# A change to a kernel

A Trainium2 kernel in Tile for eight cores. Each change is traced through the code before it is run; then its result is given, and at the end why.

## The inputs

From the reference program:

~~~python
kernel_name = 'mk_audio_tower_d1_tok_audfeat1024_r4_dab1db'
~~~

The reference program's inputs, by name, type and shape, before any split over the cores:

~~~text
x: bfloat16 [16, 128, 750]
L0_tok_W: bfloat16 [256, 128]
L0_tok_b: bfloat16 [256]
L0_attn_Wd: bfloat16 [2, 256, 64]
L0_attn_bd: bfloat16 [2, 64]
L0_attn_Wi: bfloat16 [2, 256, 64]
L0_attn_bi: bfloat16 [2, 64]
L0_attn_A_log: bfloat16 [2, 64]
L0_attn_Wo: bfloat16 [2, 64, 256]
L0_attn_bo: bfloat16 [2, 256]
L0_attn_Ws: bfloat16 [2, 64, 256]
L0_attn_bs: bfloat16 [2, 256]
L0_attn_gamma: bfloat16 [256]
L0_attn_beta: bfloat16 [256]
L0_ffn_router_w: bfloat16 [16, 256]
L0_ffn_correction_bias: bfloat16 [16]
L0_ffn_gate_w: bfloat16 [16, 256, 64]
L0_ffn_up_w: bfloat16 [16, 256, 64]
L0_ffn_down_w: bfloat16 [16, 64, 256]
L0_ffn_shared_gate_w: bfloat16 [512, 256]
L0_ffn_shared_up_w: bfloat16 [512, 256]
L0_ffn_shared_down_w: bfloat16 [256, 512]
~~~

## The kernel

This version passes the check below.

~~~python
import numpy as np
import ml_dtypes
import concourse.tile as tile
from contextlib import ExitStack
from concourse import mybir
from concourse.replica_groups import get_cc_xor_peer_info
BF = mybir.dt.bfloat16
F32 = mybir.dt.float32
AF = mybir.ActivationFunctionType
ALU = mybir.AluOpType
AX = mybir.AxisListType
NT = 12
P = 125
T = 750
EPS = 1e-5
CAP = 30.0
def input_shard_spec():
    return {"x": (("core_a", "core_b", "hbm"), None, None)}
def _bf(a):
    return np.ascontiguousarray(a.astype(ml_dtypes.bfloat16))
def _ewma_consts():
    a = 0.9
    s = np.arange(T)[:, None]
    t = np.arange(T)[None, :]
    d = np.abs(t - s).astype(np.float64)
    wf = np.where(s == 0, 1.0, 0.1) * np.where(t >= s, a ** d, 0.0)
    wb = np.where(s == T - 1, 1.0, 0.1) * np.where(t <= s, a ** d, 0.0)
    K = 0.5 * (wf + wb)
    k0 = np.stack([K[P * i:P * i + P, P * i:P * i + P] for i in (0, 1, 5)], axis=1)
    V = np.zeros((P, 6, 12))
    C = np.zeros((12, T))
    p = np.arange(P)
    for m in range(6):
        vf = 0.05 * a ** (P - 1 - p)
        vb = 0.05 * a ** p
        if m == 0:
            vf[0] *= 10.0
        if m == 5:
            vb[-1] *= 10.0
        V[:, m, m] = vf
        V[:, m, 6 + m] = vb
        for i in range(6):
            if i > m:
                C[m, P * i:P * i + P] = a ** (p + 1 + P * (i - m - 1))
            if i < m:
                C[6 + m, P * i:P * i + P] = a ** (P - p + P * (m - i - 1))
    return k0, V, C
def _blobs():
    k0, V, C = _ewma_consts()
    ident = np.eye(128)
    cen = (np.eye(256) - 1.0 / 256).reshape(2, 128, 256).transpose(1, 0, 2).reshape(128, 512)
    pad = lambda z: np.concatenate([z, np.zeros((128 - z.shape[0], z.shape[1]))], 0)
    ones = np.full((128, 64), 1.0 / 256)
    a = np.concatenate([pad(k0.reshape(P, 375)), pad(V.reshape(P, 72))], 1)
    sel = np.zeros((5, 256))
    sel[[0, 2, 4], 64] = 1.0
    sel[[0, 2, 4], 128 + 0] = 1.0
    b = np.concatenate([cen, ones, pad(sel)], 1)
    lt = np.zeros((4, 4))
    for g in range(4):
        lt[g, :g] = -1e-38
    r = np.tile(lt.reshape(1, 16), (128, 1)).astype(np.float32)
    return _bf(ident), _bf(a), _bf(C), _bf(b), r
def kernel(tc, ins, outs):
    nc = tc.nc
    out = outs[0]
    cI, cA, cC, cB, cR = _blobs()
    dI = nc.inline_tensor(cI, name="cblob_i")
    dA = nc.inline_tensor(cA, name="cblob_a")
    dC = nc.inline_tensor(cC, name="cblob_c")
    dB = nc.inline_tensor(cB, name="cblob_b")
    dR = nc.inline_tensor(cR, name="cblob_r")
    V, S, G, PE = nc.vector, nc.scalar, nc.gpsimd, nc.tensor
    EN = mybir.EngineType
    with ExitStack() as es:
        wp = es.enter_context(tc.sbuf_pool(name="w", bufs=1))
        wf = es.enter_context(tc.sbuf_pool(name="wf", bufs=4))
        pp = es.enter_context(tc.psum_pool(name="ps", bufs=8))
        es.enter_context(tc.manual_schedule(engines={EN.PE, EN.Activation, EN.DVE, EN.Pool, EN.SP}))
        wks = ExitStack()
        wk = wks.enter_context(tc.sbuf_pool(name="wk", bufs=2))
        def sb(shape, dt=BF, name=None):
            return wp.tile(shape, dt, name=name)
        def ps(shape=(128, 512), dt=F32):
            return pp.tile(list(shape), dt, tag="ps", name="ps")
        wt = sb([128, 512], name="wt")
        V.memset(wt[:], 0.0)
        xs = sb([128, 2, T], name="xs")
        ident_t = sb([128, 128], name="ident")
        nc.scalar.dma_start(out=ident_t[:], in_=dI[:, :])
        nc.sync.dma_start(out=xs[:, 0, :], in_=ins["x"][0, :, :])
        A = sb([128, 447], name="A")
        nc.scalar.dma_start(out=A[:], in_=dA[:, :])
        nc.sync.dma_start(out=xs[:, 1, :], in_=ins["x"][1, :, :])
        W = sb([128, 2, 128], name="W")
        nc.scalar.dma_start(out=W[:], in_=ins["L0_tok_W"].rearrange("(k p) c -> p k c", p=128))
        S.preload_act_table_set("natural_log_exp_and_others")
        B = sb([128, 832], name="B")
        nc.sync.dma_start(out=B[:], in_=dB[:, :])
        Cc = sb([12, T], name="Cc")
        nc.gpsimd.dma_start(out=Cc[:], in_=dC[:, :])
        R5 = sb([5, 256], name="R5")
        nc.gpsimd.dma_start(out=R5[0:1, :], in_=ins["L0_tok_b"][None, :])
        nc.gpsimd.dma_start(out=R5[1:3, :], in_=ins["L0_attn_bo"][:, :])
        nc.gpsimd.dma_start(out=R5[3:5, :], in_=ins["L0_attn_bs"][:, :])
        V6 = sb([6, 64], name="V6")
        nc.gpsimd.dma_start(out=V6[0:2, :], in_=ins["L0_attn_bd"][:, :])
        nc.gpsimd.dma_start(out=V6[2:4, :], in_=ins["L0_attn_bi"][:, :])
        nc.gpsimd.dma_start(out=V6[4:6, :], in_=ins["L0_attn_A_log"][:, :])
        Wdi = sb([128, 2, 2, 128], name="Wdi")
        nc.sync.dma_start(out=Wdi[:, :, :, 0:64].rearrange("p l k n -> p (l k) n"),
                          in_=ins["L0_attn_Wd"].rearrange("l (k p) n -> p (l k) n", p=128))
        nc.sync.dma_start(out=Wdi[:, :, :, 64:128].rearrange("p l k n -> p (l k) n"),
                          in_=ins["L0_attn_Wi"].rearrange("l (k p) n -> p (l k) n", p=128))
        WoS = sb([128, 2, 256], name="WoS")
        WsS = sb([128, 2, 256], name="WsS")
        for h in range(2):
            nc.sync.dma_start(out=WoS[64 * h:64 * h + 64], in_=ins["L0_attn_Wo"].rearrange("l n d -> n l d"))
            nc.sync.dma_start(out=WsS[64 * h:64 * h + 64], in_=ins["L0_attn_Ws"].rearrange("l n d -> n l d"))
        sg = sb([128, 4, 256], name="sg")
        su = sb([128, 4, 256], name="su")
        sd = sb([128, 2, 512], name="sd")
        nc.sync.dma_start(out=sg[:], in_=ins["L0_ffn_shared_gate_w"].rearrange("(k p) c -> p k c", p=128))
        nc.sync.dma_start(out=su[:], in_=ins["L0_ffn_shared_up_w"].rearrange("(k p) c -> p k c", p=128))
        rw = sb([16, 256], name="rw")
        nc.sync.dma_start(out=rw[:], in_=ins["L0_ffn_router_w"][:, :])
        Rc = sb([128, 16], F32, name="Rc")
        nc.sync.dma_start(out=Rc[:], in_=dR[:, :])
        cb16 = sb([128, 16], name="cb16")
        nc.sync.dma_start(out=cb16[:], in_=ins["L0_ffn_correction_bias"][None, :].broadcast_to([128, 16]))
        gwr = sb([128, 2, 16, 64], name="gwr")
        uwr = sb([128, 2, 16, 64], name="uwr")
        dwn = sb([128, 12, 256], name="dwn")
        for k in range(2):
            nc.sync.dma_start(out=gwr[:, k], in_=ins["L0_ffn_gate_w"][:, 128 * k:128 * k + 128, :].rearrange("e p h -> p e h"))
            nc.sync.dma_start(out=uwr[:, k], in_=ins["L0_ffn_up_w"][:, 128 * k:128 * k + 128, :].rearrange("e p h -> p e h"))
        nc.sync.dma_start(out=sd[:], in_=ins["L0_ffn_shared_down_w"].rearrange("(k p) c -> p k c", p=128))
        for m in range(8):
            nc.sync.dma_start(out=dwn[:, 4 + m, :], in_=ins["L0_ffn_down_w"][:, 8 * m:8 * m + 8, :])
        ident = ident_t[:]
        def k0(i):
            v = 0 if i == 0 else (2 if i == 5 else 1)
            return A[0:P, 125 * v:125 * v + 125]
        def vrow(i):
            return A[0:P, 375 + 12 * i:387 + 12 * i]
        cen = B[:, 0:512].rearrange("p (k m) -> p k m", k=2)
        ones = B[:, 512:576]
        sel = B[0:5, 576:832].rearrange("p (b m) -> p b m", b=2)
        one128 = sb([128, 128], name="one128")
        G.memset(one128[:], 1.0 / 256)
        BD = sb([128, 2, 2, 128], name="BD")
        G.memset(BD[:], 0.0)
        ZZ = sb([128, 2, 256], name="ZZ")
        ZZc = sb([128, 4, 256], name="ZZc")
        for b in range(2):
            G.memset(ZZc[64 - 64 * b:128 - 64 * b, b, :], 0.0)
        stz = sb([128, 2, 128], name="stz")
        G.memset(stz[:], 0.0)
        G.memset(stz[64:128, 0, 64:65], 1.0)
        G.memset(stz[0:64, 1, 0:1], 1.0)
        V6d = sb([6, 2, 64], name="V6d")
        for dp in range(2):
            G.tensor_copy(V6d[:, dp, :], V6[:])
        hsx = sb([128, 2, T], name="hsx")
        ob = sb([128, NT, 256], name="ob")
        def warm(n, rhs=None):
            w = ps()
            for _ in range(n):
                PE.matmul(w[:], lhsT=wt[:, 0:128], rhs=wt[:] if rhs is None else rhs, start=True, stop=True)
        warm(6)
        xT = sb([P, 2, 6, 128], name="xT")
        E = sb([128, 2, T], name="E")
        for b in range(2):
            for hf, cp in enumerate((V.tensor_copy, S.copy)):
                pt = ps((P, 3, 128), BF)
                for i in range(3):
                    PE.transpose(pt[:, i, :], xs[:, b, P * (3 * hf + i):P * (3 * hf + i) + P], ident)
                cp(xT[:, b, 3 * hf:3 * hf + 3], pt[:])
        vs = sb([12, 2, 128], name="vs")
        for b in range(2):
            pv = ps((12, 128))
            for i in range(6):
                PE.matmul(pv[:], lhsT=vrow(i), rhs=xT[:, b, i, :], start=(i == 0), stop=(i == 5))
            (V.tensor_copy if b == 0 else S.copy)(vs[:, b, :], pv[:])
            if b == 0:
                T1 = sb([128, 2, 128], name="T1")
                p1 = ps()
                for m in range(2):
                    for k in range(2):
                        PE.matmul(p1[:, 128 * m:128 * m + 128], lhsT=cen[:, k, 128 * m:128 * m + 128], rhs=W[:, k, :], start=(k == 0), stop=(k == 1))
                S.copy(T1[:].rearrange("p k n -> p (k n)"), p1[:, 0:256])
        def ewma(b, j):
            pe = ps()
            PE.matmul(pe[:, 0:375], lhsT=vs[:, b, :], rhs=Cc[:, 375 * j:375 * j + 375], start=True, stop=False)
            for q in range(3):
                i = 3 * j + q
                PE.matmul(pe[:, P * q:P * q + P], lhsT=xT[:, b, i, :], rhs=k0(i), start=False, stop=(q == 2))
            return pe
        sq = sb([128, 2, T], name="sq")
        r1 = sb([128, T], F32, name="r1")
        M = sb([128, 128], name="M")
        bcf = sb([128, 2], F32, name="bcf")
        bcb = sb([128, 2], name="bcb")
        bsq = sb([128, 2], name="bsq")
        g2 = sb([128, 1], F32, name="g2")
        eps1 = sb([128, 1], F32, name="eps1")
        bcol = sb([128, 8], F32, name="bcol")
        def quad(b, j):
            py = ps()
            PE.matmul(py[:, 0:375], lhsT=M[:], rhs=E[:, b, 375 * j:375 * j + 375], start=True, stop=True)
            return py
        def prod(py, b, j):
            cs = slice(375 * j, 375 * j + 375)
            V.scalar_tensor_tensor(sq[:, b, cs], py[:, 0:375], g2[:, 0:1], E[:, b, cs], op0=ALU.add, op1=ALU.mult)
        def ones_sum(j):
            pr = ps()
            for b in range(2):
                PE.matmul(pr[64 * b:64 * b + 64, 0:375], lhsT=ones, rhs=sq[:, b, 375 * j:375 * j + 375], start=True, stop=True)
            return pr
        def ln1(pr, j):
            S.activation(r1[:, 375 * j:375 * j + 375], pr[:, 0:375], AF.Ln, bias=eps1[:])
        def exp1(j):
            cs = slice(375 * j, 375 * j + 375)
            S.activation(r1[:, cs], r1[:, cs], AF.Exp, scale=-0.5)
        pE00 = ewma(0, 0)
        p1 = ps()
        for k in range(2):
            PE.matmul(p1[:, 8 * k:8 * k + 5], lhsT=R5[:, 128 * k:128 * k + 128], rhs=ident[0:5, 0:5], start=True, stop=True)
        RT = sb([128, 2, 5], name="RT")
        S.copy(RT[:], p1[:, 0:16].rearrange("p (k f) -> p k f", k=2)[:, :, 0:5])
        rs = sb([128, 2, 2], name="rs")
        G.tensor_tensor(rs[:, :, 0:1], RT[:, :, 1:2], RT[:, :, 3:4], op=ALU.add)
        rsf = sb([128, 2, 1], F32, name="rsf")
        G.tensor_tensor(rsf[:], RT[:, :, 0:1], RT[:, :, 2:3], op=ALU.add)
        G.tensor_tensor(rs[:, :, 1:2], rsf[:], RT[:, :, 4:5], op=ALU.add)
        G.memset(ob[96:128], 0.0)
        G.memset(hsx[64:128, 0, :], 1.0)
        G.memset(hsx[0:64, 1, :], 1.0)
        mhalf = sb([P, NT], F32, name="mhalf")
        G.memset(mhalf[:], -0.5)
        epsc = sb([128, 1], F32, name="epsc")
        G.memset(epsc[:], EPS)
        pM = ps()
        for k in range(2):
            PE.matmul(pM[:, 0:128], lhsT=T1[:, k, :], rhs=T1[:, k, :], start=(k == 0), stop=(k == 1))
        S.copy(M[:], pM[:, 0:128])
        V.tensor_copy(E[:, 0, 0:375], pE00[:, 0:375])
        pb = ps()
        for m in range(2):
            for k in range(2):
                PE.matmul(pb[:, m:m + 1], lhsT=cen[:, k, 128 * m:128 * m + 128], rhs=RT[:, k, 0:1], start=(k == 0), stop=(k == 1))
        pE10 = ewma(1, 0)
        S.copy(E[:, 1, 0:375], pE10[:, 0:375])
        V.tensor_copy(bcb[:], pb[:, 0:2])
        V.tensor_copy(bcf[:], pb[:, 0:2])
        V.tensor_tensor(bsq[:], bcf[:], bcf[:], op=ALU.mult)
        y00 = quad(0, 0)
        pg = ps()
        for k in range(2):
            PE.matmul(pg[:, 0:1], lhsT=W[:, k, :], rhs=bcb[:, k:k + 1], start=(k == 0), stop=(k == 1))
        for k in range(2):
            PE.matmul(pg[:, 1:2], lhsT=one128[:], rhs=bsq[:, k:k + 1], start=(k == 0), stop=(k == 1))
        Gm = sb([128, 2, 64], name="Gm")
        p1 = ps()
        for k in range(2):
            PE.matmul(p1[:, 0:128], lhsT=T1[:, k, :], rhs=Wdi[:, 0, k, :], start=(k == 0), stop=(k == 1))
        S.copy(Gm[:].rearrange("p u n -> p (u n)"), p1[:, 0:128])
        V.tensor_scalar(g2[:], pg[:, 0:1], 2.0, None, op0=ALU.mult)
        V.tensor_scalar(eps1[:], pg[:, 1:2], EPS, None, op0=ALU.add)
        pE01 = ewma(0, 1)
        y10 = quad(1, 0)
        prod(y00, 0, 0)
        S.copy(E[:, 0, 375:750], pE01[:, 0:375])
        pE11 = ewma(1, 1)
        prod(y10, 1, 0)
        S.copy(E[:, 1, 375:750], pE11[:, 0:375])
        y01 = quad(0, 1)
        pr0 = ones_sum(0)
        y11 = quad(1, 1)
        def pre0(j, u):
            pd = ps()
            for b in range(2):
                PE.matmul(pd[64 * b:64 * b + 64, 0:375], lhsT=Gm[:, u, :], rhs=E[:, b, 375 * j:375 * j + 375], start=True, stop=True)
            return pd
        pd0 = pre0(0, 0)
        pc6 = ps()
        for u in range(2):
            for dp in range(2):
                hh = slice(64 * dp, 64 * dp + 64)
                for k in range(2):
                    PE.matmul(pc6[hh, u:u + 1], lhsT=Wdi[:, 0, k, 64 * u:64 * u + 64], rhs=bcb[:, k:k + 1], start=(k == 0), stop=(k == 1))
                for k in range(2):
                    PE.matmul(pc6[hh, 2 + u:3 + u], lhsT=Wdi[:, 1, k, 64 * u:64 * u + 64], rhs=rs[:, k, 0:1], start=(k == 0), stop=(k == 1))
        for m in range(2):
            for k in range(2):
                PE.matmul(pc6[:, 10 + m:11 + m], lhsT=cen[:, k, 128 * m:128 * m + 128], rhs=rs[:, k, 1:2], start=(k == 0), stop=(k == 1))
        PE.matmul(pc6[:, 4:10], lhsT=V6d[:].rearrange("p a n -> p (a n)"), rhs=ident[0:6, 0:6], start=True, stop=True)
        prod(y01, 0, 1)
        prod(y11, 1, 1)
        vc = sb([128, 12], F32, name="vc")
        V.tensor_copy(vc[:], pc6[:, 0:12])
        nA = sb([128, 2], F32, name="nA")
        at = sb([128, 2], F32, name="at")
        hs1 = sb([128, T], name="hs1")
        hs2 = sb([128, T], name="hs2")
        def soft_t(xd, bd):
            t = wk.tile([128, 375], F32, name="t")
            V.tensor_scalar(t[:], xd, bd, CAP, op0=ALU.add, op1=ALU.min)
            return t
        def soft_e(t):
            S.activation(t[:], t[:], AF.Exp)
            S.activation(t[:], t[:], AF.Ln, bias=1.0)
        def delta(xd, bd, t):
            dl = wk.tile([128, 375], F32, name="dl")
            V.scalar_tensor_tensor(dl[:], xd, bd, t[:], op0=ALU.add, op1=ALU.max)
            return dl
        def decay(l, dl):
            dc = wk.tile([128, 375], F32, name="dc")
            S.activation(dc[:], dl[:], AF.Exp, scale=nA[:, l:l + 1])
            return dc
        def drive(xu, bu, dl):
            dr = wk.tile([128, 375], F32, name="dr")
            V.scalar_tensor_tensor(dr[:], xu, bu, dl[:], op0=ALU.add, op1=ALU.mult)
            return dr
        def scan(hs, j, dc, dr):
            V.tensor_tensor_scan(hs[:, 375 * j:375 * j + 375], dc[:], dr[:],
                                 0.0 if j == 0 else hs[:, 374:375], op0=ALU.mult, op1=ALU.add)
        def xdel(pd, g, j):
            xd = wk.tile([128, 375], F32, name="xd")
            V.scalar_tensor_tensor(xd[:], pd[:, 0:375], g, r1[:, 375 * j:375 * j + 375], op0=ALU.add, op1=ALU.mult)
            return xd
        gw = sb([128, 2, 12, 128], name="gw")
        uw = sb([128, 2, 12, 128], name="uw")
        def permute(dst, srcr, k):
            G.tensor_copy(dst[:, k, 4:12, :].rearrange("p m (e r) -> p m e r", e=16),
                          srcr[:, k].rearrange("p e (m r) -> p m e r", m=8))
        def turn(src):
            pt = ps((128, 4, 128), BF)
            for m in range(4):
                PE.transpose(pt[:, m, :], src(m), ident)
            return pt
        pu0 = pre0(0, 1)
        ln1(pr0, 0)
        exp1(0)
        ue0 = wk.tile([128, 375], F32, name="ue")
        S.activation(ue0[:], pu0[:, 0:375], AF.Identity, bias=vc[:, 1:2])
        xu0 = wk.tile([128, 375], F32, name="xu")
        G.tensor_tensor(xu0[:], ue0[:], r1[:, 0:375], op=ALU.mult)
        pr1 = ones_sum(1)
        pd1, pu1 = pre0(1, 0), pre0(1, 1)
        xd0 = xdel(pd0, vc[:, 0:1], 0)
        t0 = soft_t(xd0[:], vc[:, 4:5])
        V.tensor_scalar(at[:], vc[:, 8:10], CAP, None, op0=ALU.min)
        ln1(pr1, 1)
        exp1(1)
        S.activation(t0[:], t0[:], AF.Exp)
        S.activation(at[:], at[:], AF.Exp)
        S.activation(t0[:], t0[:], AF.Ln, bias=1.0)
        S.activation(at[:], at[:], AF.Ln, bias=1.0)
        xd1 = xdel(pd1, vc[:, 0:1], 1)
        t1 = soft_t(xd1[:], vc[:, 4:5])
        dl0 = delta(xd0[:], vc[:, 4:5], t0)
        V.tensor_tensor(at[:], at[:], vc[:, 8:10], op=ALU.max)
        V.tensor_scalar(nA[:], at[:], -1.0, None, op0=ALU.mult)
        ue1 = wk.tile([128, 375], F32, name="ue")
        S.activation(ue1[:], pu1[:, 0:375], AF.Identity, bias=vc[:, 1:2])
        xu1 = wk.tile([128, 375], F32, name="xu")
        G.tensor_tensor(xu1[:], ue1[:], r1[:, 375:750], op=ALU.mult)
        permute(gw, gwr, 0)
        permute(uw, uwr, 0)
        permute(gw, gwr, 1)
        trs = []
        for s, srcw in enumerate((WoS, WsS)):
            tr = sb([128, 4, 128], name=f"tr{s}")
            trs.append((tr, turn(lambda q: srcw[:, q // 2, 128 * (q % 2):128 * (q % 2) + 128])))
        pgw = [turn(lambda m: sg[:, m, 128 * k:128 * k + 128]) for k in range(2)]
        warm(11)
        soft_e(t1)
        dc0 = decay(0, dl0)
        dr0 = drive(xu0[:], vc[:, 6:7], dl0)
        dl1 = delta(xd1[:], vc[:, 4:5], t1)
        S.copy(trs[0][0][:], trs[0][1][:])
        dc1 = decay(0, dl1)
        scan(hs1, 0, dc0, dr0)
        S.copy(trs[1][0][:], trs[1][1][:])
        dr1 = drive(xu1[:], vc[:, 6:7], dl1)
        V.tensor_tensor(bcol[:, 4:5], vc[:, 2:3], vc[:, 5:6], op=ALU.add)
        V.tensor_tensor(bcol[:, 5:6], vc[:, 3:4], vc[:, 7:8], op=ALU.add)
        scan(hs1, 1, dc1, dr1)
        zmp = ps()
        for s in range(2):
            tr = trs[s][0]
            p1 = ps()
            for k in range(2):
                PE.matmul(p1[:, 0:128], lhsT=tr[:, k, :], rhs=Wdi[:, 1, k, :], start=(k == 0), stop=(k == 1))
            for k in range(2):
                PE.matmul(zmp[:, s:s + 1], lhsT=tr[:, 2 + k, :], rhs=ones[:, 0:1], start=(k == 0), stop=(k == 1))
            for q in range(2):
                S.copy(BD[64 * q:64 * q + 64, s, :, 64 * q:64 * q + 64],
                       p1[64 * q:64 * q + 64, 0:128].rearrange("p (u n) -> p u n", u=2))
        zm = sb([128, 4], F32, name="zm")
        for k in range(2):
            S.copy(gw[:, k, 0:4, :], pgw[k][:])
        V.tensor_copy(zm[:, 0:2], zmp[:, 0:2])
        for b in range(2):
            hh = slice(64 * b, 64 * b + 64)
            for dst, srcw, c in ((b, WoS, 0), (2 + b, WsS, 1)):
                G.tensor_tensor(ZZc[hh, dst, :], srcw[hh, 1, :], zm[hh, c:c + 1].broadcast_to([64, 256]), op=ALU.subtract)
        permute(uw, uwr, 1)
        pds = []
        def state_mm(u, j):
            pd = ps()
            PE.matmul(pd[:, 0:375], lhsT=BD[:, 0, u, :], rhs=hs1[:, 375 * j:375 * j + 375], start=True, stop=False)
            pds.append(pd)
        def const_mm(i, u):
            PE.matmul(pds[i][:, 0:375], lhsT=BD[:, 1, u, :], rhs=hs1[:, T - 1:T].broadcast_to([128, 375]), start=False, stop=True)
        WT = sb([128, 256], name="WT")
        WcT = sb([128, 256], name="WcT")
        p1 = ps()
        for k in range(2):
            PE.matmul(p1[:, 0:256], lhsT=W[:, k, :], rhs=cen[:, k, :], start=(k == 0), stop=(k == 1))
        S.copy(WcT[:], p1[:, 0:256])
        state_mm(0, 0)
        state_mm(1, 0)
        const_mm(0, 0)
        state_mm(0, 1)
        const_mm(2, 0)
        state_mm(1, 1)
        const_mm(3, 1)
        const_mm(1, 1)
        t0 = soft_t(pds[0][:, 0:375], bcol[:, 4:5])
        t1 = soft_t(pds[2][:, 0:375], bcol[:, 4:5])
        soft_e(t0)
        dl0 = delta(pds[0][:, 0:375], bcol[:, 4:5], t0)
        soft_e(t1)
        dr0 = drive(pds[1][:, 0:375], bcol[:, 5:6], dl0)
        rT = sb([128, 2, 16], name="rT")
        pr = ps((128, 2, 16), BF)
        for k in range(2):
            PE.transpose(pr[:, k, :], rw[:, 128 * k:128 * k + 128], ident[0:16, 0:16])
        puw = [turn(lambda m: su[:, m, 128 * k:128 * k + 128]) for k in range(2)]
        dc0 = decay(1, dl0)
        ue = wk.tile([128, 375], F32, name="ue")
        S.activation(ue[:], pds[3][:, 0:375], AF.Identity, bias=bcol[:, 5:6])
        dl1 = delta(pds[2][:, 0:375], bcol[:, 4:5], t1)
        dc1 = decay(1, dl1)
        scan(hs2, 0, dc0, dr0)
        dr1 = wk.tile([128, 375], F32, name="dr")
        G.tensor_tensor(dr1[:], ue[:], dl1[:], op=ALU.mult)
        scan(hs2, 1, dc1, dr1)
        for k in range(2):
            S.copy(uw[:, k, 0:4, :], puw[k][:])
        S.copy(rT[:], pr[:])
        for k in range(2):
            pt = turn(lambda m: sd[:, k, 128 * m:128 * m + 128])
            S.copy(dwn[:, 0:4, 128 * k:128 * k + 128], pt[:])
        warm(5, uw[:, 1, 4:8, :])
        WX = sb([128, 2, 256], name="WX")
        cc2 = sb([128, 2, 2], F32, name="cc2")
        xfT = sb([128, 2, NT * P], name="xfT")
        ve = sb([P, NT], F32, name="ve")
        rr = sb([P, NT], name="rr")
        for b in range(2):
            hh = slice(64 * b, 64 * b + 64)
            G.tensor_copy(ZZ[hh, b, :], WsS[hh, 1, :])
            G.tensor_copy(WX[hh, b, :], WoS[hh, 1, :])
        for b in range(2):
            hh = slice(64 * b, 64 * b + 64)
            G.tensor_copy(stz[hh, b, 64 - 64 * b:65 - 64 * b], hs2[hh, T - 1:T])
        for b in range(2):
            hh = slice(64 * b, 64 * b + 64)
            G.tensor_copy(hsx[hh, b, :], hs2[hh, :])
        pm, aux, xcs, s2s, rbs = {}, {}, {}, {}, {}
        def hc2(c):
            b, j = divmod(c, 2)
            cs = slice(375 * j, 375 * j + 375)
            for m in range(2):
                ms = slice(128 * m, 128 * m + 128)
                pm[c, m] = ps()
                PE.matmul(pm[c, m][:, 0:375], lhsT=WcT[:, ms], rhs=E[:, b, cs], start=True, stop=False)
                PE.matmul(pm[c, m][:, 0:375], lhsT=ZZc[:, b, ms], rhs=hs2[:, cs], start=False, stop=True)
        def cen2(c, m, eng):
            if m == 0:
                xcs[c] = wf.tile([128, 2, 375], BF, name="xcc")
            col = cc2[:, c // 2, m:m + 1]
            if eng is S:
                S.activation(xcs[c][:, m, :], pm[c, m][:, 0:375], AF.Identity, bias=col)
            else:
                V.tensor_scalar(xcs[c][:, m, :], pm[c, m][:, 0:375], col, None, op0=ALU.add)
        def sq2(c):
            s2s[c] = wf.tile([128, 2, 375], BF, name="s2")
            V.tensor_tensor(s2s[c][:], xcs[c][:], xcs[c][:], op=ALU.mult)
        def var2(c):
            aux[c] = ps()
            for q in range(3):
                for m in range(2):
                    PE.matmul(aux[c][0:P, q:q + 1], lhsT=s2s[c][:, m, P * q:P * q + P], rhs=one128[:, 0:1], start=(m == 0), stop=(m == 1))
        def ve2(c):
            gs = slice(3 * c, 3 * c + 3)
            V.tensor_scalar(ve[:, gs], aux[c][0:P, 0:3], EPS, None, op0=ALU.add)
            G.tensor_tensor(rr[:, gs], ve[:, gs], mhalf[:, gs], op=ALU.pow)
        def lnexp2(c):
            gs = slice(3 * c, 3 * c + 3)
            S.activation(ve[:, gs], aux[c][0:P, 0:3], AF.Ln, bias=epsc[0:P])
            S.activation(rr[:, gs], ve[:, gs], AF.Exp, scale=-0.5)
        def norm_ps(c):
            for m in range(2):
                V.tensor_tensor(xfT[:, m, 375 * c:375 * c + 375], xcs[c][:, m, :], aux[c][:, 16:391], op=ALU.mult)
        def rstd2(c):
            for q in range(3):
                g = 3 * c + q
                PE.matmul(aux[c][:, 16 + P * q:16 + P * q + P], lhsT=rr[:, g:g + 1].broadcast_to([P, 128]), rhs=ident[0:P, 0:P], start=True, stop=True)
        def rcopy2(c):
            rbs[c] = wf.tile([128, 375], BF, name="rb")
            S.copy(rbs[c][:], aux[c][:, 16:391])
        def norm2(c):
            V.tensor_tensor(xfT[:, :, 375 * c:375 * c + 375], xcs[c][:], rbs[c][:, None, :].broadcast_to([128, 2, 375]), op=ALU.mult)
        hc2(0)
        for b in range(2):
            hh = slice(64 * b, 64 * b + 64)
            pcc = ps()
            for m in range(2):
                PE.matmul(pcc[:, m:m + 1], lhsT=ZZc[hh, 2 + b, 128 * m:128 * m + 128], rhs=hs2[hh, T - 1:T], start=True, stop=True)
            V.tensor_tensor(cc2[:, b, :], pcc[:, 0:2], vc[:, 10:12], op=ALU.add)
        hc2(2)
        s2s[0] = wf.tile([128, 2, 375], BF, name="s2")
        for m in range(2):
            S.activation(s2s[0][:, m, :], pm[0, m][:, 0:375], AF.Square, bias=cc2[:, 0, m:m + 1])
        var2(0)
        hc2(1)
        cen2(0, 0, V)
        cen2(0, 1, V)
        cen2(2, 0, S)
        lnexp2(0)
        S.preload_act_table_set("silu_and_others")
        cen2(2, 1, V)
        sq2(2)
        rstd2(0)
        norm_ps(0)
        hc2(3)
        var2(2)
        ve2(2)
        cen2(1, 0, V)
        cen2(1, 1, V)
        cen2(3, 0, S)
        cen2(3, 1, S)
        sq2(1)
        def ln2_rest():
            sq2(3)
            yield
            rstd2(2)
            norm_ps(2)
            yield
            var2(1)
            ve2(1)
            yield
            var2(3)
            ve2(3)
            yield
            rstd2(1)
            norm_ps(1)
            yield
            rstd2(3)
            norm_ps(3)
            yield
        wks.close()
        evp = es.enter_context(tc.sbuf_pool(name="evp", bufs=1))
        every = [evp.tile([128, 8, 3, 256], BF, name=f"every{c}") for c in range(4)]
        def residual_pieces():
            for b in range(2):
                oh = slice(64 - 64 * b, 128 - 64 * b)
                p1 = ps()
                PE.matmul(p1[:, 0:256], lhsT=sel[:, b, :], rhs=R5[:], start=True, stop=True)
                S.copy(ZZ[oh, b, :], p1[oh, 0:256])
                yield
            p1 = ps()
            for k in range(2):
                PE.matmul(p1[:, 128 * k:128 * k + 128], lhsT=W[:, k, :], rhs=ident, start=True, stop=True)
            S.copy(WT[:], p1[:, 0:256])
            yield
            for b in range(2):
                oh = slice(64 - 64 * b, 128 - 64 * b)
                p1 = ps()
                PE.matmul(p1[:, 0:256], lhsT=stz[:, b, :], rhs=ZZ[:, b, :], start=True, stop=True)
                S.copy(WX[oh, b, :], p1[oh, 0:256])
                yield
        N = NT
        lg = sb([P, N, 16], F32, name="lg")
        cb = sb([128, 16], F32, name="cb")
        cw = sb([P, N, 16, 8], name="cw")
        cbc = xs[:].rearrange("p b t -> p (b t)")
        mkp = sb([P, N, 20], F32, name="mkp")
        mrp = sb([P, N, 20], F32, name="mrp")
        def pool_late():
            G.tensor_copy(cb[:], cb16[:])
            G.memset(mkp[:, :, 16:20], -3e30)
            yield
        def rt(shape, name, dt=F32):
            return sb([P] + shape, dt, name=name)
        def logits(gs):
            pl = ps((P, 6, 16))
            for i, g in enumerate(gs):
                for k in range(2):
                    yield lambda g=g, i=i, k=k: PE.matmul(pl[:, i, :], lhsT=xfT[:, k, P * g:P * g + P], rhs=rT[:, k, :], start=(k == 0), stop=(k == 1))
            g0 = gs[0]
            S.activation(lg[:].rearrange("p (b j q) h -> p b j (q h)", b=2, j=2)[:, :, g0 // 3], pl[:].rearrange("p (b q) h -> p b (q h)", b=2), AF.Tanh, scale=0.5)
        def router():
            fl = lambda a: a.rearrange("p a b -> p (a b)")
            sc = rt([N, 16], "sc")
            V.tensor_scalar(sc[:], lg[:], 0.5, 0.5, op0=ALU.mult, op1=ALU.add)
            yield
            sbv = rt([N, 16], "sbv")
            V.tensor_tensor(sbv[:], sc[:], cb[0:P, None, :].broadcast_to([P, N, 16]), op=ALU.add)
            pr = sbv[:].rearrange("p t (g h) -> p (t g) h", h=2)
            mx = rt([N * 4, 2], "mx")
            sm = rt([N * 4, 2], "sm")
            V.tensor_tensor(fl(mx[:]), pr[:, :, 0], pr[:, :, 1], op=ALU.max)
            V.tensor_tensor(fl(sm[:]), pr[:, :, 0], pr[:, :, 1], op=ALU.add)
            yield
            ga = rt([N * 4], "ga")
            gs = rt([N, 4], "gs")
            V.tensor_tensor(ga[:], sm[:, :, 0], sm[:, :, 1], op=ALU.max)
            V.tensor_tensor(fl(gs[:]), mx[:, :, 0], mx[:, :, 1], op=ALU.add)
            V.tensor_tensor(fl(gs[:]), fl(gs[:]), ga[:], op=ALU.max)
            yield
            gj = gs[:, :, None, :].broadcast_to([P, N, 4, 4])
            gi = gs[:, :, :, None].broadcast_to([P, N, 4, 4])
            c1 = rt([N, 4, 4], "c1")
            V.tensor_tensor(c1[:], gj, gi, op=ALU.subtract)
            V.tensor_tensor(c1[:], c1[:], Rc[0:P, None, :].broadcast_to([P, N, 16]).rearrange("p t (a b) -> p t a b", a=4), op=ALU.is_gt)
            yield
            rk = rt([N * 4], "rk")
            V.tensor_reduce(rk[:], c1[:].rearrange("p t a b -> p (t a) b"), axis=AX.X, op=ALU.add)
            pen = rt([N, 4], "pen")
            V.tensor_scalar(fl(pen[:]), rk[:], 1.5, -1e30, op0=ALU.is_gt, op1=ALU.mult)
            V.tensor_tensor(mkp[:, :, 0:16].rearrange("p t (g e) -> p t g e", g=4), sbv[:].rearrange("p t (g e) -> p t g e", g=4),
                            pen[:, :, :, None].broadcast_to([P, N, 4, 4]), op=ALU.add)
            yield
            t8 = rt([N, 8], "t8")
            for g in range(N):
                V.max(t8[:, g, :], mkp[:, g, 0:16])
            yield
            V.memset(t8[:, :, 4:8], -3e30)
            for g in range(N):
                V.match_replace(mrp[:, g, :], t8[:, g, :], mkp[:, g, :], -5e30)
            yield
            wv = rt([N, 16], "wv")
            V.scalar_tensor_tensor(wv[:], mrp[:, :, 0:16], -4e30, sc[:], op0=ALU.is_lt, op1=ALU.mult)
            ws = rt([N], "ws")
            V.tensor_reduce(ws[:], wv[:], axis=AX.X, op=ALU.add)
            V.tensor_scalar(ws[:], ws[:], 1e-20, None, op0=ALU.add)
            V.reciprocal(ws[:], ws[:])
            V.tensor_tensor(wv[:], wv[:], ws[:, :, None].broadcast_to([P, N, 16]), op=ALU.mult)
            yield
            for c in range(4):
                V.tensor_copy(cw[:, 3 * c:3 * c + 3], wv[:, 3 * c:3 * c + 3, :, None].broadcast_to([P, 3, 16, 8]))
            yield
        def spread(c):
            pc = ps()
            for q in range(3):
                g = 3 * c + q
                PE.matmul(pc[:, P * q:P * q + P], lhsT=cw[:, g].rearrange("p e r -> p (e r)"), rhs=ident[0:P, 0:P], start=True, stop=True)
            S.copy(cbc[:, 375 * c:375 * c + 375], pc[:, 0:375])
        H = sb([128, 12, NT * P], name="H")
        filler = []
        def fill():
            if filler:
                f = next(filler[0], None)
                if f is None:
                    filler.pop(0)
                else:
                    f()
        def gate_up(m, t0, n, how):
            cs = slice(t0, t0 + n)
            pg = ps()
            for k in range(2):
                PE.matmul(pg[:, 0:n], lhsT=gw[:, k, m, :], rhs=xfT[:, k, cs], start=(k == 0), stop=(k == 1))
                fill()
            pu = ps()
            for k in range(2):
                PE.matmul(pu[:, 0:n], lhsT=uw[:, k, m, :], rhs=xfT[:, k, cs], start=(k == 0), stop=(k == 1))
                fill()
            sl = wf.tile([128, 500], BF, name="sl")
            S.activation(sl[:, 0:n], pg[:, 0:n], AF.Silu)
            if how == "p":
                uc = wf.tile([128, 500], BF, name="uc")
                S.copy(uc[:, 0:n], pu[:, 0:n])
                G.tensor_tensor(H[:, m, cs], sl[:, 0:n], uc[:, 0:n], op=ALU.mult)
                return
            if how != "d":
                s2 = wf.tile([128, 500], BF, name="sw")
                (G if how == "wg" else V).tensor_tensor(s2[:, 0:n], sl[:, 0:n], cbc[:, cs], op=ALU.mult)
                sl = s2
            V.tensor_tensor(H[:, m, cs], sl[:, 0:n], pu[:, 0:n], op=ALU.mult)
        outv = out.rearrange("b t d -> (b t) d").rearrange("(r g p) d -> p r g d", r=8, p=P)
        def down(g, eng):
            b, i = divmod(g, 6)
            ts = slice(P * i, P * i + P)
            po = ps((P, 256))
            PE.matmul(po[:], lhsT=E[:, b, ts], rhs=WT[:], start=True, stop=False)
            PE.matmul(po[:], lhsT=hsx[:, b, ts], rhs=WX[:, b, :], start=False, stop=False)
            for m in range(12):
                PE.matmul(po[:], lhsT=H[:, m, P * g:P * g + P], rhs=dwn[:, m, :], start=False, stop=(m == 11))
            if eng is S:
                S.copy(ob[0:P, g, :], po[:])
            else:
                V.tensor_copy(ob[0:P, g, :], po[:])
        def slot(g0, n):
            c, q0 = divmod(g0, 3)
            return every[c][:].rearrange("p r q d -> p (r q d)")[:, 2048 * q0:2048 * (q0 + n)].rearrange("p (r f) -> p r f", r=8)
        def send(cc, parts):
            for arm in tc.SwitchCoreId([EN.Pool, EN.SP], n=128):
                rank = arm.logical % 8
                to = get_cc_xor_peer_info(arm.logical, rank, node_id_4=arm.node_id_4)
                for sem, g0, n in parts:
                    cc.remote_dma(slot(g0, n)[:, rank], ob[:, g0:g0 + n].rearrange("p q d -> p (q d)"), remote_sem=sem,
                                  pid=to.peer_pid, routing_id=to.peer_routing_id, dma_engine_mask=to.peer_dma_mask)
                if rank:
                    continue
                total = 0
                for r in range(8):
                    fr = get_cc_xor_peer_info(arm.logical + r, r, node_id_4=arm.node_id_4)
                    total += bin(fr.peer_dma_mask).count("1")
                for sem, g0, n in parts:
                    ev = slot(g0, n)
                    cc.wait_inc(sem, total, acquire=[ev])
                    land = ev.rearrange("p r (q d) -> p r q d", q=n)
                    for q in range(n):
                        nc.sync.dma_start(out=outv[0:112, :, g0 + q, :], in_=land[0:112, :, q])
                        nc.sync.dma_start(out=outv[112:P, :, g0 + q, :], in_=land[112:P, :, q])
        rit = router()
        def step(n=1):
            for _ in range(n):
                next(rit, None)
        def shared(u):
            c, m = divmod(u, 4)
            c = (0, 2, 1, 3)[c]
            gate_up(m, 375 * c, 375, "p" if u % 2 == 0 or u in (1, 11, 13) else "d")
        rp = residual_pieces()
        lr = ln2_rest()
        pl = pool_late()
        for u in range(16):
            shared(u)
            next(lr, None)
            if u == 3:
                filler.append(logits([0, 1, 2, 6, 7, 8]))
            elif u == 7:
                filler.append(logits([3, 4, 5, 9, 10, 11]))
            if u >= 7:
                next(pl, None)
            if u >= 11:
                step(2)
            if u >= 7:
                next(rp, None)
        step(20)
        for _ in pl:
            pass
        for _ in rp:
            pass
        step(20)
        sends = [[(0, 3)], [(3, 3)], [(6, 1), (7, 1), (8, 1)], [(9, 1), (10, 1), (11, 1)]]
        with tc.collective(replica_groups=[list(range(8))], shared_outs=[e[:] for e in every], sems=8) as cc:
            sems = iter(cc.sems)
            def flush(c):
                for g in range(3 * c, 3 * c + 3):
                    down(g, S)
                send(cc, [(next(sems), g0, n) for g0, n in sends[c]])
            for m in range(4, 12):
                gate_up(m, 0, 375, "d" if m in (6, 9) else "p")
                if m == 10:
                    spread(0)
                elif m == 11:
                    spread(1)
            for m0 in (4, 6, 8, 10):
                V.tensor_tensor(H[:, m0:m0 + 2, 0:375], H[:, m0:m0 + 2, 0:375], cbc[:, None, 0:375].broadcast_to([128, 2, 375]), op=ALU.mult)
            for c in range(1, 4):
                for m in range(4, 12):
                    gate_up(m, 375 * c, 375, "wg" if (m % 2 == 0 and m < 11) else "wd")
                    if m == 6:
                        flush(c - 1)
                    if c == 1 and m in (4, 5):
                        spread(m - 2)
            flush(3)
~~~

## The check

Each version is built for the chip and then run in the instruction-level simulator with its race detector on. The run must end, and the outputs must be finite and agree with the reference within bounds. A version can fail by a data race, a semaphore race, a deadlock, NaN or inf, wrong values, a read of memory that it has not written, or a refusal by the build. The simulator fills memory that was never written with NaN and refuses most reads of bytes that still belong to an earlier tile. Tile gives a tile its slot at its first write; tiles of one tag take their slots in the order in which the code first writes them, while other ready work may be reordered; a deadlock over slots is found when the kernel is built.

## Change 1, to the kernel above

~~~diff
--- before.py
+++ after.py
@@ -276,6 +276,14 @@
         S.copy(E[:, 1, 375:750], pE11[:, 0:375])
         y01 = quad(0, 1)
         pr0 = ones_sum(0)
+        pc6 = ps()
+        def col6(pc, l, u, rhs, o):
+            for dp in range(2):
+                for k in range(2):
+                    PE.matmul(pc[64 * dp:64 * dp + 64, o:o + 1], lhsT=Wdi[:, l, k, 64 * u:64 * u + 64], rhs=rhs(k), start=(k == 0), stop=(k == 1))
+        for u in range(2):
+            col6(pc6, 0, u, lambda k: bcb[:, k:k + 1], u)
+        PE.matmul(pc6[:, 2:8], lhsT=V6d[:].rearrange("p a n -> p (a n)"), rhs=ident[0:6, 0:6], start=True, stop=True)
         y11 = quad(1, 1)
         def pre0(j, u):
             pd = ps()
@@ -283,22 +291,11 @@
                 PE.matmul(pd[64 * b:64 * b + 64, 0:375], lhsT=Gm[:, u, :], rhs=E[:, b, 375 * j:375 * j + 375], start=True, stop=True)
             return pd
         pd0 = pre0(0, 0)
-        pc6 = ps()
-        for u in range(2):
-            for dp in range(2):
-                hh = slice(64 * dp, 64 * dp + 64)
-                for k in range(2):
-                    PE.matmul(pc6[hh, u:u + 1], lhsT=Wdi[:, 0, k, 64 * u:64 * u + 64], rhs=bcb[:, k:k + 1], start=(k == 0), stop=(k == 1))
-                for k in range(2):
-                    PE.matmul(pc6[hh, 2 + u:3 + u], lhsT=Wdi[:, 1, k, 64 * u:64 * u + 64], rhs=rs[:, k, 0:1], start=(k == 0), stop=(k == 1))
-        for m in range(2):
-            for k in range(2):
-                PE.matmul(pc6[:, 10 + m:11 + m], lhsT=cen[:, k, 128 * m:128 * m + 128], rhs=rs[:, k, 1:2], start=(k == 0), stop=(k == 1))
-        PE.matmul(pc6[:, 4:10], lhsT=V6d[:].rearrange("p a n -> p (a n)"), rhs=ident[0:6, 0:6], start=True, stop=True)
         prod(y01, 0, 1)
+        vc = sb([128, 8], F32, name="vc")
+        V.tensor_copy(vc[:], pc6[:, 0:8])
+        vd = sb([128, 4], F32, name="vd")
         prod(y11, 1, 1)
-        vc = sb([128, 12], F32, name="vc")
-        V.tensor_copy(vc[:], pc6[:, 0:12])
         nA = sb([128, 2], F32, name="nA")
         at = sb([128, 2], F32, name="at")
         hs1 = sb([128, T], name="hs1")
@@ -322,9 +319,12 @@
             dr = wk.tile([128, 375], F32, name="dr")
             V.scalar_tensor_tensor(dr[:], xu, bu, dl[:], op0=ALU.add, op1=ALU.mult)
             return dr
+        HV = ((0, 188), (188, 375))
         def scan(hs, j, dc, dr):
-            V.tensor_tensor_scan(hs[:, 375 * j:375 * j + 375], dc[:], dr[:],
-                                 0.0 if j == 0 else hs[:, 374:375], op0=ALU.mult, op1=ALU.add)
+            for a, b in ((0, 375),) if j == 0 else HV:
+                o = 375 * j + a
+                V.tensor_tensor_scan(hs[:, o:375 * j + b], dc[:, a:b], dr[:, a:b],
+                                     0.0 if j == 0 else hs[:, o - 1:o], op0=ALU.mult, op1=ALU.add)
         def xdel(pd, g, j):
             xd = wk.tile([128, 375], F32, name="xd")
             V.scalar_tensor_tensor(xd[:], pd[:, 0:375], g, r1[:, 375 * j:375 * j + 375], op0=ALU.add, op1=ALU.mult)
@@ -346,11 +346,18 @@
         S.activation(ue0[:], pu0[:, 0:375], AF.Identity, bias=vc[:, 1:2])
         xu0 = wk.tile([128, 375], F32, name="xu")
         G.tensor_tensor(xu0[:], ue0[:], r1[:, 0:375], op=ALU.mult)
+        permute(gw, gwr, 0)
         pr1 = ones_sum(1)
         pd1, pu1 = pre0(1, 0), pre0(1, 1)
+        pc7 = ps()
+        for u in range(2):
+            col6(pc7, 1, u, lambda k: rs[:, k, 0:1], u)
+        for m in range(2):
+            for k in range(2):
+                PE.matmul(pc7[:, 2 + m:3 + m], lhsT=cen[:, k, 128 * m:128 * m + 128], rhs=rs[:, k, 1:2], start=(k == 0), stop=(k == 1))
         xd0 = xdel(pd0, vc[:, 0:1], 0)
-        t0 = soft_t(xd0[:], vc[:, 4:5])
-        V.tensor_scalar(at[:], vc[:, 8:10], CAP, None, op0=ALU.min)
+        t0 = soft_t(xd0[:], vc[:, 2:3])
+        V.tensor_scalar(at[:], vc[:, 6:8], CAP, None, op0=ALU.min)
         ln1(pr1, 1)
         exp1(1)
         S.activation(t0[:], t0[:], AF.Exp)
@@ -358,17 +365,18 @@
         S.activation(t0[:], t0[:], AF.Ln, bias=1.0)
         S.activation(at[:], at[:], AF.Ln, bias=1.0)
         xd1 = xdel(pd1, vc[:, 0:1], 1)
-        t1 = soft_t(xd1[:], vc[:, 4:5])
-        dl0 = delta(xd0[:], vc[:, 4:5], t0)
-        V.tensor_tensor(at[:], at[:], vc[:, 8:10], op=ALU.max)
+        t1 = soft_t(xd1[:], vc[:, 2:3])
+        dl0 = delta(xd0[:], vc[:, 2:3], t0)
+        V.tensor_tensor(at[:], at[:], vc[:, 6:8], op=ALU.max)
         V.tensor_scalar(nA[:], at[:], -1.0, None, op0=ALU.mult)
+        V.tensor_copy(vd[:], pc7[:, 0:4])
+        V.tensor_tensor(bcol[:, 4:5], vd[:, 0:1], vc[:, 3:4], op=ALU.add)
+        V.tensor_tensor(bcol[:, 5:6], vd[:, 1:2], vc[:, 5:6], op=ALU.add)
         ue1 = wk.tile([128, 375], F32, name="ue")
         S.activation(ue1[:], pu1[:, 0:375], AF.Identity, bias=vc[:, 1:2])
         xu1 = wk.tile([128, 375], F32, name="xu")
         G.tensor_tensor(xu1[:], ue1[:], r1[:, 375:750], op=ALU.mult)
-        permute(gw, gwr, 0)
-        permute(uw, uwr, 0)
-        permute(gw, gwr, 1)
+        G.tensor_tensor(xu1[:], xu1[:], vc[:, 4:5].broadcast_to([128, 375]), op=ALU.add)
         trs = []
         for s, srcw in enumerate((WoS, WsS)):
             tr = sb([128, 4, 128], name=f"tr{s}")
@@ -377,15 +385,16 @@
         warm(11)
         soft_e(t1)
         dc0 = decay(0, dl0)
-        dr0 = drive(xu0[:], vc[:, 6:7], dl0)
-        dl1 = delta(xd1[:], vc[:, 4:5], t1)
+        dr0 = drive(xu0[:], vc[:, 4:5], dl0)
+        dl1 = delta(xd1[:], vc[:, 2:3], t1)
         S.copy(trs[0][0][:], trs[0][1][:])
         dc1 = decay(0, dl1)
         scan(hs1, 0, dc0, dr0)
         S.copy(trs[1][0][:], trs[1][1][:])
-        dr1 = drive(xu1[:], vc[:, 6:7], dl1)
-        V.tensor_tensor(bcol[:, 4:5], vc[:, 2:3], vc[:, 5:6], op=ALU.add)
-        V.tensor_tensor(bcol[:, 5:6], vc[:, 3:4], vc[:, 7:8], op=ALU.add)
+        dr1 = wk.tile([128, 375], F32, name="dr")
+        for a, b in HV:
+            G.tensor_tensor(dr1[:, a:b], xu1[:, a:b], dl1[:, a:b], op=ALU.mult)
+        permute(uw, uwr, 0)
         scan(hs1, 1, dc1, dr1)
         zmp = ps()
         for s in range(2):
@@ -406,7 +415,7 @@
             hh = slice(64 * b, 64 * b + 64)
             for dst, srcw, c in ((b, WoS, 0), (2 + b, WsS, 1)):
                 G.tensor_tensor(ZZc[hh, dst, :], srcw[hh, 1, :], zm[hh, c:c + 1].broadcast_to([64, 256]), op=ALU.subtract)
-        permute(uw, uwr, 1)
+        permute(gw, gwr, 1)
         pds = []
         def state_mm(u, j):
             pd = ps()
@@ -446,15 +455,17 @@
         dc1 = decay(1, dl1)
         scan(hs2, 0, dc0, dr0)
         dr1 = wk.tile([128, 375], F32, name="dr")
-        G.tensor_tensor(dr1[:], ue[:], dl1[:], op=ALU.mult)
+        for a, b in HV:
+            G.tensor_tensor(dr1[:, a:b], ue[:, a:b], dl1[:, a:b], op=ALU.mult)
         scan(hs2, 1, dc1, dr1)
+        permute(uw, uwr, 1)
         for k in range(2):
             S.copy(uw[:, k, 0:4, :], puw[k][:])
         S.copy(rT[:], pr[:])
         for k in range(2):
             pt = turn(lambda m: sd[:, k, 128 * m:128 * m + 128])
             S.copy(dwn[:, 0:4, 128 * k:128 * k + 128], pt[:])
-        warm(5, uw[:, 1, 4:8, :])
+        warm(5, uw[:, 1, 0:4, :])
         WX = sb([128, 2, 256], name="WX")
         cc2 = sb([128, 2, 2], F32, name="cc2")
         xfT = sb([128, 2, NT * P], name="xfT")
@@ -521,7 +532,7 @@
             pcc = ps()
             for m in range(2):
                 PE.matmul(pcc[:, m:m + 1], lhsT=ZZc[hh, 2 + b, 128 * m:128 * m + 128], rhs=hs2[hh, T - 1:T], start=True, stop=True)
-            V.tensor_tensor(cc2[:, b, :], pcc[:, 0:2], vc[:, 10:12], op=ALU.add)
+            V.tensor_tensor(cc2[:, b, :], pcc[:, 0:2], vd[:, 2:4], op=ALU.add)
         hc2(2)
         s2s[0] = wf.tile([128, 2, 375], BF, name="s2")
         for m in range(2):
~~~

### Trace

1. Hunks in order.
 - `pc6` moves ahead of `y11`. It shrinks to 8 columns: 0:2 from layer 0, 2:8 from `V6d`. The helper `col6` is new.
 - `vc` becomes [128, 8] and is copied between the two `prod` calls; `vd` [128, 4] is new.
 - `scan` splits j = 1 by `HV`.
 - `permute(gw, gwr, 0)` moves up. `pc7` (tag "ps") is new and holds layer 1 and bias columns 0:4.
 - The column indices of `vc` are renumbered; the `vd` copy is new, and the `bcol` sums move up.
 - `xu1` gets an in-place add on GpSimd, and layer 0's `dr1` becomes a GpSimd product in two halves.
 - `permute(uw, uwr, 0)`, `permute(gw, gwr, 1)` and `permute(uw, uwr, 1)` move later in the Pool order.
 - Layer 1's `dr1` is written in halves, `warm(5, ...)` reads `uw[:, 1, 0:4, :]`, and `cc2` reads `vd[:, 2:4]`.

2. Column map. Old `vc`: 0:2 layer 0, 2:4 layer 1, 4:10 `V6`, 10:12 `cen`. `V6` rows are bd0, bd1, bi0, bi1, A0, A1. New `vc`: 2 = bd0, 3 = bd1, 4 = bi0, 5 = bi1, 6:8 = A_log. Old 4 becomes 2 in `soft_t` and `delta`; old 8:10 becomes 6:8 in both `at` lines; old 6 becomes 4 in `drive`. Old 2 + 5 becomes `vd[:, 0:1]` + `vc[:, 3:4]`, and old 3 + 7 becomes `vd[:, 1:2]` + `vc[:, 5:6]`. Old 10:12 becomes `vd[:, 2:4]`, which `pc7[:, 2 + m:3 + m]` fills. The uses of columns 0 and 1 stay. Every read has its old quantity.

3. Are all the bytes of `pc6[:, 0:8]` and `pc7[:, 0:4]` written before the copies? For u = 0 and 1, `col6` runs dp = 0 (partitions 0:64) and dp = 1 (64:128), so columns 0 and 1 cover 128 partitions. The `V6d` product has M = 128 and covers 2:8. In `pc7`, `col6` covers 0 and 1, and the `cen` products with M = 128 cover 2 and 3. Nothing is left unwritten.

4. Do the start flags damage one another inside these banks? In the Trainium skill's PSUM page, a `first_mm` clears the written-bits of the whole bank over the quadrants it writes, but leaves the data. In `col6` each group is k = 0 with start, then k = 1 at once on the same column, so no other start falls between them. The next group clears bits of finished columns only; their values stay. No group is open when another opens.

5. Inputs of the moved products. `bcb` is written by `V.tensor_copy(bcb[:], pb[:, 0:2])` before `y00`; `V6d` by GpSimd copies near the top; `Wdi[:, 0]` was already read by the `Gm` product. `pc7` reads `rs`, written early by GpSimd, and `Wdi[:, 1]`, loaded early. The `rhs` lambdas take k as argument, and u is passed by value.

6. Can eight "ps" slots lock up, with PE in written order? From `y01` the first writes are y01, pr0, pc6, y11, pd0, pu0, pr1, pd1, pu1, pc7, two turns, two `pgw`, the warm tile.
 - V runs `prod(y00)`, `prod(y10)`, `prod(y01)`, the `vc` copy, `prod(y11)`. `pc6` precedes `y11` on PE, so the `vc` copy waits only for earlier PE work.
 - `pr1` reads `sq` from `prod(y11)`; by then y01, pc6 and y11 have had their last reads. Before `pc7`, at most pr0, pd0, pu0, pr1, pd1 and pu1 hold slots, six.
 - `pc7` is the seventh and the first turn the eighth. A further turn may wait, but ln1 of `pr0`, `ue0`, ln1 of `pr1` and the `xdel` calls free slots without any later PE work. The `vd` copy needs just `pc7`.
 - At `zmp`: two turns, two `pgw`, warm, `zmp` and two `p1` make eight. The turns leave through `S.copy(trs[...])`, ahead of the BD copies. No cycle appears.

7. Does ScalarE's order stall? It runs ln1, exp1, `ue0`, ln1 of `pr1`. `ue0` needs `pu0` and `vc`; `vc` needs neither `r1` nor `pu0`. That closes it.

8. The GpSimd queue is now xu0, permute gw 0, xu1 product, xu1 add, dr1 halves, permute uw 0, ZZc, permute gw 1, layer 1 dr1 halves, permute uw 1, ZZ copies. The halves need `dl1`, which V writes before `scan(hs1, 1, ...)`, the operation waiting for them. ZZc needs `zm`, from `zmp`, whose operands are the turns and `ones`. V's layer 1 scan waits for `dr1` of layer 1, whose inputs `ue` and `dl1` come before that scan on their queues. No back edge.

9. Operands of the new GpSimd operations: `xu1`, `vc[:, 4:5].broadcast_to([128, 375])` and `dl1` are all SBUF F32, so its lack of PSUM access is not touched. The same [P, 1] broadcast form stands in the ZZc line. `xu1` is read and written at equal addresses, and each core keeps its own 16 partitions, so the add followed by the product has no cross-core read; Tile records the dependence as well.

10. Value of `dr1`: formerly (xu1 + bi0) · dl1 on V, now an add then a multiply over 0:188 and 188:375, 375 columns in all. The `dr` tag has two slots with the first-write order dr0, dr1, dr0, dr1. The third waits for `scan(hs1, 0)` and the fourth for `scan(hs1, 1)`, both earlier on V.

11. Scan halves at j = 1: a = 0 gives o = 375, writes 375:563, seed `hs[:, 374:375]`. a = 188 gives o = 563, writes 563:750, seed `hs[:, 562:563]`, the last column of the first half. Would V read that seed stale? The Trainium skill's VectorE page warns that the pipeline drain does not protect a same-engine read-after-write; Tile generates the semaphore from the overlap at column 562, as for the 374 seed. The seed is now rounded to bf16 once more, a relative error of about 0.2 to 0.4 percent at one step, which the decay fades; `hs` is stored in bf16 anyway.

12. Permutes against other writers. `permute` writes rows 4:12 of `gw` or `uw`; `S.copy` writes 0:4, disjoint bytes. `warm(5, uw[:, 1, 0:4, :])` reads what `S.copy(uw[:, k, 0:4, :], puw[k][:])` wrote just above, 4 × 128 = 512 columns as before. That copy depends on the `su` turns, so PE waits for finished earlier work. `gate_up` with m ≥ 4 reads rows 4:12 far after the last permute in code.

13. Space: `vc` falls by 16 bytes per partition and `vd` adds 16; growth is nil apart from padding.

14. Weighing: no fault was met. The riskiest new access is the second half-scan's seed `hs[:, o - 1:o]` at 562, closed by the first half's write of 375:563 with a tracked dependence on one tile; next is slot pressure around `pc7`, closed by `prod(y11)` feeding `pr1`. The forecast is that it passes.

Verdict before the run: it passes the check (chance of passing: 90 in 100).

### Result

The version passed the check.

## Why change 1 passed

A near version read memory that it had not written, or went out of bounds:

~~~text
concourse.bass_interp.WorkerFailure: Worker process crashed during simulation: 1 (exit code 1), 2 (exit code 1), 3 (exit code 1), 4 (exit code 1), 5 (exit code 1), 6 (exit code 1), 7 (exit code 1), 8 (exit code 1)
Worker 1 raised RuntimeError: Attempt to read data for sbuf tensor uw_348 (id: 61) accessed memory that's uninitialized
(The other workers' errors are in this exception's `raised`, and on stderr.)
~~~

From that version to this one:

~~~diff
--- before.py
+++ after.py
@@ -347,4 +347,5 @@
         xu0 = wk.tile([128, 375], F32, name="xu")
         G.tensor_tensor(xu0[:], ue0[:], r1[:, 0:375], op=ALU.mult)
+        permute(gw, gwr, 0)
         pr1 = ones_sum(1)
         pd1, pu1 = pre0(1, 0), pre0(1, 1)
@@ -394,5 +395,5 @@
         for a, b in HV:
             G.tensor_tensor(dr1[:, a:b], xu1[:, a:b], dl1[:, a:b], op=ALU.mult)
-        permute(gw, gwr, 0)
+        permute(uw, uwr, 0)
         scan(hs1, 1, dc1, dr1)
         zmp = ps()
@@ -416,5 +417,4 @@
                 G.tensor_tensor(ZZc[hh, dst, :], srcw[hh, 1, :], zm[hh, c:c + 1].broadcast_to([64, 256]), op=ALU.subtract)
         permute(gw, gwr, 1)
-        permute(uw, uwr, 0)
         pds = []
         def state_mm(u, j):
@@ -459,4 +459,5 @@
             G.tensor_tensor(dr1[:, a:b], ue[:, a:b], dl1[:, a:b], op=ALU.mult)
         scan(hs2, 1, dc1, dr1)
+        permute(uw, uwr, 1)
         for k in range(2):
             S.copy(uw[:, k, 0:4, :], puw[k][:])
@@ -465,5 +466,5 @@
             pt = turn(lambda m: sd[:, k, 128 * m:128 * m + 128])
             S.copy(dwn[:, 0:4, 128 * k:128 * k + 128], pt[:])
-        warm(5, uw[:, 1, 4:8, :])
+        warm(5, uw[:, 1, 0:4, :])
         WX = sb([128, 2, 256], name="WX")
         cc2 = sb([128, 2, 2], F32, name="cc2")
~~~

The change moves three of the four `permute` calls that fill rows 4:12 of `gw` and `uw` later, and the fourth, `gw` 0, up. This is where it could most easily have broken: a half of `uw` left without a writer. Here each pair still occurs once, and `permute(uw, uwr, 1)` follows `scan(hs2, 1, dc1, dr1)`.

The near version held `permute(gw, gwr, 0)`, `permute(gw, gwr, 1)` and `permute(uw, uwr, 0)`. The diff adds `permute(uw, uwr, 1)` and removes no other copy of it, so that version had none. Rows 4:12 of `uw[:, 1]` were never written, since `S.copy(uw[:, k, 0:4, :], puw[k][:])` fills rows 0:4 only. The message names `uw_348` as uninitialized. The reading line is likely `warm(5, uw[:, 1, 4:8, :])`, the first in code; `gate_up` with m from 4 would read the same rows later.

The passing version restores the writer, and `warm` reads rows 0:4, written just above. Changing only the `warm` line would leave `gate_up` reading unwritten rows (not run).

The rule, from the check and the message: a tile's bytes need a writer of that tile before a matmul such as those of `warm` or `gate_up` first reads them. Tile orders a read behind the writes that stand before it in the code; it cannot supply one that is missing.

On a chip. No chip run of this version is shown, and a pass in the simulator leaves that open.

The trace in hindsight. The forecast was right. Steps 8 and 12 decided it: step 8 lists all four permutes on the Pool queue, gw 0, uw 0, gw 1 and uw 1, and step 12 checks that `warm` reads the rows 0:4 that `S.copy` wrote and that `gate_up` comes after the last permute. Recounted: eight slots at `zmp`, half-scans 375:563 and 563:750, 512 warm columns, 16 bytes off `vc` and 16 for `vd`. Step 14 ranks the scan seed as riskiest, whereas the near run broke on `uw` coverage. The pass settles the slot doubt around `pc7` and the seed's extra rounding within the check's bounds.

To carry over. When a change moves several writers that each fill part of one buffer, list every (buffer, half) pair and confirm that each still has one writer before the first read, warm-up matmuls included.
